# A change to a kernel

A Trainium2 kernel in raw Bass for eight cores. Each change is traced through the code before it is run; then its result is given, and at the end why.

## The inputs

From the reference program:

~~~python
kernel_name = 'mk_recurrent_d1_jaxref_2048_fd1d37'
def setup_inputs(seed: int = 0):
    np.random.seed(seed)
    _w = jnp.asarray
    def _L0_attn_setup():
        import jax, jax.numpy as jnp
        import numpy as np
        N_EMBD = 2048
        N_Q_HEAD = 16
        N_KV_HEADS = 4
        HEAD_SIZE = N_EMBD // N_Q_HEAD
        GROUP = N_Q_HEAD // N_KV_HEADS
        ROPE_BASE = 10000.0
        def apply_rope(x, seq_offset=0):
            B, H, T, D = x.shape
            half = D // 2
            inv_freq = 1.0 / ROPE_BASE ** (jnp.arange(0, half, dtype=jnp.float32) / half)
            pos = jnp.arange(seq_offset, seq_offset + T, dtype=jnp.float32)
            ang = pos[:, None] * inv_freq[None, :]
            cos = jnp.cos(ang)[None, None].astype(x.dtype)
            sin = jnp.sin(ang)[None, None].astype(x.dtype)
            x1, x2 = (x[..., :half], x[..., half:])
            return jnp.concatenate([x1 * cos - x2 * sin, x2 * cos + x1 * sin], axis=-1)
        key = jax.random.key(seed)
        k0, k1, k2, k3, k4 = jax.random.split(key, 5)
        B, T = (4, 2048)
        s = 1.0 / np.sqrt(N_EMBD)
        x = jax.random.normal(k0, (B, T, N_EMBD), dtype=jnp.float32)
        Wq = jax.random.normal(k1, (N_Q_HEAD * HEAD_SIZE, N_EMBD), dtype=jnp.float32) * s
        Wk = jax.random.normal(k2, (N_KV_HEADS * HEAD_SIZE, N_EMBD), dtype=jnp.float32) * s
        Wv = jax.random.normal(k3, (N_KV_HEADS * HEAD_SIZE, N_EMBD), dtype=jnp.float32) * s
        Wp = jax.random.normal(k4, (N_EMBD, N_Q_HEAD * HEAD_SIZE), dtype=jnp.float32) * s
        return {'x': x, 'Wq': Wq, 'Wk': Wk, 'Wv': Wv, 'Wp': Wp}
    _L0_attn_in = _L0_attn_setup()
    def _L0_ffn_setup():
        import jax, jax.numpy as jnp
        import numpy as np
        ZERO_POINT = 128.0
        def _dequant(wq, scale):
            return (wq.astype(jnp.float32) - ZERO_POINT) * scale[:, None]
        key = jax.random.key(seed)
        ks = jax.random.split(key, 7)
        H, I = (2048, 8192)
        B, S = (2, 2048)
        hidden_state = jax.random.normal(ks[0], (B, S, H), dtype=jnp.float32)
        gate_w = jax.random.randint(ks[1], (I, H), 0, 256, dtype=jnp.int32)
        up_w = jax.random.randint(ks[2], (I, H), 0, 256, dtype=jnp.int32)
        down_w = jax.random.randint(ks[3], (H, I), 0, 256, dtype=jnp.int32)
        gate_scale = jax.random.uniform(ks[4], (I,), dtype=jnp.float32) * 0.02
        up_scale = jax.random.uniform(ks[5], (I,), dtype=jnp.float32) * 0.02
        down_scale = jax.random.uniform(ks[6], (H,), dtype=jnp.float32) * 0.02
        return {'hidden_state': hidden_state, 'gate_w': gate_w, 'gate_scale': gate_scale, 'up_w': up_w, 'up_scale': up_scale, 'down_w': down_w, 'down_scale': down_scale}
    _L0_ffn_in = _L0_ffn_setup()
    _d = {
        "L0_attn_x": _L0_attn_in["x"],
        "L0_attn_Wq": _L0_attn_in["Wq"],
        "L0_attn_Wk": _L0_attn_in["Wk"],
        "L0_attn_Wv": _L0_attn_in["Wv"],
        "L0_attn_Wp": _L0_attn_in["Wp"],
        "L0_ffn_gate_w": _L0_ffn_in["gate_w"],
        "L0_ffn_gate_scale": _L0_ffn_in["gate_scale"],
        "L0_ffn_up_w": _L0_ffn_in["up_w"],
        "L0_ffn_up_scale": _L0_ffn_in["up_scale"],
        "L0_ffn_down_w": _L0_ffn_in["down_w"],
        "L0_ffn_down_scale": _L0_ffn_in["down_scale"],
    }
    _x0 = _d["L0_attn_x"]
    _d["L0_attn_x"] = jax.random.normal(jax.random.fold_in(jax.random.key(seed), 1), (8, 2048, 2048), dtype=_x0.dtype)
    del _x0
    return _d
~~~

## The kernel

This version passes the check below. Parts that the changes do not touch are left out, as marked.

~~~python
import numpy as np
from contextlib import ExitStack
import concourse.bass as bass
import concourse.mybir as mybir
from concourse.bass_utils import run_bass_kernel_spmd
from concourse.alu_op_type import AluOpType as OP
F32 = mybir.dt.float32
BF16 = mybir.dt.bfloat16
I32 = mybir.dt.int32
AF = mybir.ActivationFunctionType
AX = mybir.AxisListType.X
T = 2048
CD = 2048
FI = 8192
NT = 16
NCC = 16
NIC = 64
NU = 256
NP = NU // 2
SC = float(1.0 / np.sqrt(128.0))
KB = 1024
SEM_NAMES = (
    ["cst", "msk", "tab", "a_st", "a_mv", "a_sd", "a_rc", "a_mb", "a_xn", "a_tp", "a_ev",
     "kv_mm", "rp", "v_ev", "q_mm", "wv_ld", "prep", "t_sum", "kt_ld", "v_ld",
# ... lines 25 to 31 stand in the diff
    + [f"wq_ld{r}" for r in range(2)] + [f"w_ld{r}" for r in range(2)]
    + [f"qp_ld{r}" for r in range(2)] + [f"y_st{r}" for r in range(2)]
# ... lines 34 to 41 stand in the diff
    return g, tt, h4, 128 * (tt + 1)
def chunks(u):
    s = unit(u)[3]
# ... lines 45 to 50 left out
NS = 128
F16 = mybir.dt.float16
YORD = [0, 1, 2, 3]
CJOBS = ([(cb, jc) for cb in range(4) for jc in YORD[0:2]]
         + [(cb, jc) for jc in YORD[2:4] for cb in range(4)]
         + [(cb, jc) for cq in range(1, 4) for jc in YORD for cb in range(4 * cq, 4 * cq + 4)])
CBANK = [5, 7, 6, 0, 1, 2, 3, 4]
def y_last(jc):
    return max(p for p in range(NP) if unit(2 * p)[1] // 4 == jc)
def step(n):
    return n // 4, n // 2, n % 2, n % 4 >= 2
def early(n):
    return [] if n in (32, 64, 96) else [2 * n]
def late(n):
# ... lines 65 to 70 stand in the diff
    S = {n: es.enter_context(nc.semaphore(n)) for n in SEM_NAMES}
    def din(name, shape, dt):
        return nc.dram_tensor(name, shape, dt, kind="ExternalInput").ap()
    x_d = din("x", [T, CD], F32)
    xT_d = din("xT", [CD, T], F32)
# ... lines 76 to 81 left out
    dw_d = din("dw", [32, 128, 4096], I32)
# ... lines 83 to 85 left out
    cos_d = din("cost", [128, T], F32)
    sin_d = din("sint", [128, T], F32)
    idn_d = din("idn", [128, 128], BF16)
# ... lines 89 to 100 stand in the diff
    idh = small("idh_s", 128, F16)
    msk = small("msk_s", 128, BF16)
    gs_c = small("gs_c", 64)
# ... lines 104 to 109 stand in the diff
    rc = [small(f"rc{r}", 1) for r in range(4)]
    mb = [small(f"mb{r}", 1) for r in range(4)]
    nm2 = [small(f"nm2_{r}", 2) for r in range(4)]
    nm = [small(f"nm{r}", 1) for r in range(4)]
    ls2 = [small(f"ls2_{r}", 2) for r in range(4)]
    ls = [small(f"ls{r}", 1) for r in range(4)]
    rl = [small(f"rl{r}", 1) for r in range(4)]
    def at(name, kb, cols, dt):
        with ExitStack() as tmp:
            if kb:
                tmp.enter_context(nc.sbuf_tensor(f"pad_{name}", [128, int(kb * KB)],
                                                 mybir.dt.uint8))
            return tmp.enter_context(nc.sbuf_tensor(name, [128, cols], dt))
    def bank(name, b, n, dt=F32):
        with ExitStack() as tmp:
            if b:
                tmp.enter_context(nc.psum_tensor(f"pad_{name}", [128, 512 * b], F32))
            return tmp.enter_context(
                nc.psum_tensor(name, [128, (512 if dt == F32 else 1024) * n], dt))
# ... lines 129 to 151 left out
    ga = [at(f"ga{r}", 144 + 2 * r, 512, F32) for r in range(8)]
    KT = at("KT", 176, T, BF16)
    V = at("V", 180, NT * 128, BF16)
    s1 = [at(f"s1_{r}", 184 + 2 * r, 512, F32) for r in range(2)]
    s5 = at("s5", 188, 512, F32)
    rr = at("rr", 190, 512, F32)
    qq = at("qq", 192, 512, F32)
    hs = [at(f"hs{r}", (194, 195, 196, 197, 200, 202, 203, 204)[r], 512, BF16) for r in range(8)]
    qp = [at(f"qp{r}", 198 + r, 512, BF16) for r in range(2)]
    ys = [at(f"ys{r}", 201 + 0.5 * r, 256, BF16) for r in range(2)]
    wp = [at(f"wp{r}", (160, 164, 168, 172, 144, 148, 152, 156)[r], 2048, BF16)
# ... lines 163 to 174 stand in the diff
    o_ps = bank("o_ps", 4, 1)
    X_ps = bank("X_ps", 5, 1)
# ... lines 177 to 184 stand in the diff
        return YC[jc][:, hd * 512:hd * 512 + 512]
    def sync_program(e):
        for tt in range(NT):
# ... lines 188 to 193 left out
        for q in range(64):
            h, jc = q // 4, q % 4
            e.wait_ge(S["rp"], 4 * (16 + q + 1))
            e.dma_start(q_scr[h // 4, :, 4 * jc:4 * jc + 4, h % 4, :],
                        qst[jc][:].rearrange("p (a t) -> p a t", a=4)
                        ).then_inc(S[f"q_st{jc}"], 16)
# ... lines 200 to 207 left out
        for n in range(NS):
# ... lines 209 to 214 left out
            if n in (32, 64, 96):
                load_kt(e, n // 32)
# ... lines 217 to 232 stand in the diff
        store_y(e, NS - 1)
# ... lines 234 to 269 stand in the diff
            e.wait_ge(S["s_mm"], CH0[4 * (b - 1)])
        if b == 0:
# ... lines 272 to 283 left out
    def transpose_p(e, u):
        g, tt, h4, s = unit(u)
# ... lines 286 to 291 left out
                :, 0:tt + 1, (u % 2) * 128:(u % 2) * 128 + 128],
            E[u % 2][:, 0:s]).then_inc(S[f"tr{u % 4}"], 16)
# ... lines 294 to 326 stand in the diff
            e.wait_ge(S[f"xld{t}"], 16)
            e.dma_start(wk[j][:], wk_d[j]).then_inc(S[f"wk_ld{j}"], 16)
# ... lines 329 to 339 left out
        for n in range(NS):
# ... lines 341 to 353 left out
            e.tensor_tensor(qq[:], qq[:], s5[:], OP.add).then_inc(S["c22"], 1)
# ... lines 355 to 357 left out
        e.wait_ge(S["hh"], 4 * 64)
        e.wait_ge(S["c_mm"], 8)
# ... lines 360 to 379 stand in the diff
        e.dma_start(wq[h % 2][:], wq_d[h]).then_inc(S[f"wq_ld{h % 2}"], 16)
    def load_wp(e, cb):
        e.dma_start(wp[cb % 8][:], wp_d[cb]).then_inc(S[f"wp_ld{cb % 8}"], 16)
    def load_w(e, mt):
        e.dma_start(raw[mt % 2][:], (uw_d if mt % 2 else gw_d)[mt // 2]
                    ).then_inc(S[f"w_ld{mt % 2}"], 16)
    def t_sum(e, i, dst, x, y):
        if i > 1:
            e.wait_ge(S["t_sum"], i - 1)
        e.tensor_tensor(dst, x, y, OP.subtract).then_inc(S["t_sum"], 1)
# ... lines 390 to 409 left out
    def ln_tail(e, tt):
# ... lines 411 to 415 left out
        e.scalar_tensor_tensor(mb[tt % 4][:], mv[tt % 4][:, 0:1], -1.0, rc[tt % 4][:],
                               OP.mult, OP.mult).then_inc(S["a_mb"], 1)
    def rope(e, i, ps, jc, dst, scale):
        a, b = t1[i % 2], t2[i % 2]
        c0, c1 = jc * 512, jc * 512 + 512
        e.wait_ge(S[f"cos_ld{jc}"], 32)
        if i >= 2:
            e.wait_ge(S["rp"], 4 * (i - 1))
        e.scalar_tensor_tensor(a[:], ps[:], scale, cos_b[:, c0:c1], OP.mult, OP.mult
                               ).then_inc(S["rp"], 1)
        e.scalar_tensor_tensor(b[0:64, :], ps[64:128, :], scale, sin_b[64:128, c0:c1],
                               OP.mult, OP.mult).then_inc(S["rp"], 1)
        e.scalar_tensor_tensor(b[64:128, :], ps[0:64, :], scale, sin_b[0:64, c0:c1],
                               OP.mult, OP.mult).then_inc(S["rp"], 1)
        e.wait_ge(S["rp"], 4 * i + 3)
        e.tensor_tensor(dst, a[:], b[:], OP.add).then_inc(S["rp"], 1)
    def w_sub(e, mt):
        e.wait_ge(S[f"w_ld{mt % 2}"], 16 * (mt // 2 + 1))
        e.tensor_scalar(raw[mt % 2][:], raw[mt % 2][:], -128.0, None, OP.add
                        ).then_inc(S["w_sub"], 1)
    def w_sums(e, mt, first):
        w, z = raw[mt % 2], ws[mt % 2]
        a11, a12, a21, a22 = (w[:, i * 1024:i * 1024 + 1024] for i in range(4))
        z1, z2, z3, z4 = (z[:, i * 1024:i * 1024 + 1024] for i in range(4))
        e.wait_ge(S["w_sub"], mt + 1)
        if first:
            if mt >= 2:
                e.wait_ge(S["p3"], 2 * (mt - 1))
            e.tensor_tensor(z1, a21, a22, OP.add).then_inc(S["w_sum"], 1)
            e.wait_ge(S["w_sum"], 4 * mt + 1)
            e.tensor_tensor(z2, z1, a11, OP.subtract).then_inc(S["w_sum"], 1)
        else:
            e.tensor_tensor(z3, a11, a21, OP.subtract).then_inc(S["w_sum"], 1)
            e.wait_ge(S["w_sum"], 4 * mt + 2)
            e.tensor_tensor(z4, a12, z2, OP.subtract).then_inc(S["w_sum"], 1)
    def row_max(e, u):
# ... lines 452 to 459 left out
        if len(ch) == 2:
            e.wait_ge(S["mx"], CH0[u + 1])
            e.tensor_tensor(nm[u % 4][:], nm2[u % 4][:, 0:1], nm2[u % 4][:, 1:2],
                            OP.min).then_inc(S["nmin"], 1)
    def normalise(e, u):
        ch, s = chunks(u), unit(u)[3]
        e.wait_ge(S["ex"], CH0[u + 1])
        if len(ch) == 2:
            e.tensor_tensor(ls[u % 4][:], ls2[u % 4][:, 0:1], ls2[u % 4][:, 1:2],
                            OP.add).then_inc(S["lsum"], 1)
# ... lines 470 to 474 left out
        e.tensor_scalar(E[u % 2][:, 0:s], E[u % 2][:, 0:s], rl[u % 4][:], None,
                        OP.mult).then_inc(S["nrm"], 1)
    def h_part(e, n, i, src):
        k2, mt, half, up = step(n)
# ... lines 479 to 491 stand in the diff
            ln_tail(e, tt)
        for c in range(4):
# ... lines 494 to 522 left out
        for n in range(NS):
            k2, mt, half, up = step(n)
# ... lines 525 to 529 left out
            e.tensor_tensor(rr[:], Y_ps[:], s1[n % 2][:], OP.add).then_inc(S["r"], 1)
# ... lines 531 to 538 left out
            e.tensor_tensor(qq[:], Y_ps[:], s1[n % 2][:], OP.add).then_inc(S["q"], 1)
# ... lines 540 to 548 left out
            e.tensor_tensor(rr[:], Z_ps[:], rr[:], OP.add).then_inc(S["c12"], 1)
# ... lines 550 to 553 left out
            e.tensor_tensor(s1[n % 2][:], Y_ps[:], s1[n % 2][:], OP.add
                            ).then_inc(S["c21"], 1)
            if up:
                e.wait_ge(S["c12"], n + 1)
                h_part(e, n, 2, rr)
            if more:
                if half:
# ... lines 561 to 603 stand in the diff
            e.wait_ge(S["a_rc"], tt - 3)
        e.activation(sd[tt % 4][:], mv[tt % 4][:, 1:2], AF.Sqrt, bias=eps_c[:], scale=1.0
                     ).then_inc(S["a_sd"], 1)
    def ln_apply(e, tt):
# ... lines 608 to 610 left out
        e.activation(xnb[tt % 2][:], xr[tt % 4][:], AF.Identity, bias=mb[tt % 4][:],
                     scale=rc[tt % 4][:]).then_inc(S["a_xn"], 1)
    def xnT_evict(e, tt):
        e.wait_ge(S["a_tp"], tt + 1)
        e.activation(XC[tt // 4][:].rearrange("p (c t) -> p c t", c=NCC)[
                         :, :, (tt % 4) * 128:(tt % 4 + 1) * 128],
                     tp[tt % 2][:].rearrange("p (c t) -> p c t", c=NCC),
                     AF.Identity).then_inc(S["a_ev"], 1)
    def v_evict(e, tt):
# ... lines 620 to 623 left out
        e.activation(vst[i][:], jb[i][:], AF.Identity).then_inc(S["v_ev"], 1)
    def kv_store(e, c, i):
        e.wait_ge(S["rp"], 4 * (4 * c + i + 1))
# ... lines 627 to 637 left out
    def y_evict(e, p):
# ... lines 639 to 641 left out
        e.activation(ys[p % 2][:], o_ps[:, 0:256], AF.Identity).then_inc(S["y_ev"], 1)
    def exps(e, u):
# ... lines 644 to 652 left out
        for i, (a, b) in enumerate(ch):
            e.activation(E[u % 2][:, a:b], sc[(CH0[u] + i) % 2][:, 0:b - a], AF.Exp,
                         bias=nm[u % 4][:], accum_out=ls2[u % 4][:, i:i + 1]
                         ).then_inc(S["ex"], 1)
    def gate_part(e, n, i, src):
        k2, mt, half, up = step(n)
        if k2 >= 1:
            e.wait_ge(S["hh"], 4 * (2 * (k2 - 1) + half) + i + 1)
        k = 2 * k2 + h_place(i)[0]
        e.activation(ga[4 * half + i][:], src[:], AF.Silu, scale=gs_c[:, k:k + 1]
                     ).then_inc(S["ga"], 1)
    def scalar_program(e):
        e.dma_start(idh[:], idh_d).then_inc(S["cst"], 16)
        cos_load(e, 0)
        e.dma_start(gs_c[:], gs_d).then_inc(S["tab"], 16)
        e.dma_start(us_c[:], us_d).then_inc(S["tab"], 16)
# ... lines 669 to 675 stand in the diff
            if tt >= 1:
                xnT_evict(e, tt - 1)
# ... lines 678 to 680 left out
        for c in range(4):
            t0 = 4 * c + 4
            if t0 < NT:
                ln_sqrt(e, t0 + 1)
                xnT_evict(e, t0)
# ... lines 686 to 708 left out
        for n in range(NS):
            k2, mt, half, up = step(n)
# ... lines 711 to 713 left out
            e.activation(s1[n % 2][:], X_ps[:], AF.Identity).then_inc(S["s1"], 1)
# ... lines 715 to 720 left out
            e.activation(s5[:], Z_ps[:], AF.Identity).then_inc(S["s5"], 1)
# ... lines 722 to 738 left out
            if not up:
                e.wait_ge(S["c21"], n + 1)
                gate_part(e, n, 3, s1[n % 2])
        exps(e, 2 * NS - 1)
        y_evict(e, NP - 1)
        for j, (cb, jc) in enumerate(CJOBS):
# ... lines 745 to 768 stand in the diff
            e.wait_ge(S["a_ev"], tt - 1)
        for cc in range(NCC):
# ... lines 771 to 773 left out
    def rows_job(e, dst, w, jc, done):
        for cc in range(NCC):
            i = e.matmul(dst[:], w[:, cc * 128:(cc + 1) * 128], xcol(cc, jc * 512, 512),
                         start=(cc == 0), stop=(cc == NCC - 1))
        i.then_inc(done, 1)
# ... lines 779 to 786 left out
    def v_job(e, c, i):
        tt = 4 * c + i
        if tt == 0:
            e.wait_ge(S["wv_ld"], 64)
        e.wait_ge(S["rp"], 4 * tt + 3)
# ... lines 792 to 795 left out
    def product(e, ps, w, blk, x, first, done):
# ... lines 797 to 800 left out
        i.then_inc(done, 1)
    def scores(e, u):
        g, tt, h4, s = unit(u)
# ... lines 804 to 808 left out
        for i, (a, b) in enumerate(chunks(u)):
# ... lines 810 to 812 left out
            for c0 in range(a, b, 512):
                c1 = min(c0 + 512, b)
# ... lines 815 to 820 left out
    def pv(e, p):
        g, tt, h4, s = unit(2 * p)
# ... lines 823 to 834 left out
    def proj_job(e, j):
        cb, jc = CJOBS[j]
        e.wait_ge(S[f"wp_ld{cb % 8}"], 16 * (cb // 8 + 1))
        if cb == 0:
            e.wait_ge(S[f"yc_ld{jc}"], 16)
        if j >= 8:
            e.wait_ge(S["c_ev"], j - 7)
        elif j == 0:
            piece_read(e, NS - 1, 0)
        elif j == 1:
            e.wait_ge(S["c12"], NS)
        elif j == 2:
            e.wait_ge(S["c21"], NS)
        elif j <= 6:
            e.wait_ge(S["ex"], CH0[NU])
        else:
            e.wait_ge(S["y_ev"], NP)
        for hd in range(NCC):
# ... lines 853 to 866 stand in the diff
            x_transposes(e, tt)
        for c in range(4):
# ... lines 869 to 876 left out
        for q in range(64):
            h, jc = q // 4, q % 4
# ... lines 879 to 882 left out
            else:
                e.wait_ge(S["rp"], 4 * (16 + q - 4) + 3)
            rows_job(e, jb[q % 4], wq[h % 2], jc, S["q_mm"])
        e.wait_ge(S["rp"], 4 * 80)
        e.wait_ge(S["msk"], 32)
        for n in range(NS):
            k2, mt, half, up = step(n)
# ... lines 890 to 892 left out
            e.wait_ge(S["w_sub"], mt + 1)
# ... lines 894 to 896 left out
            e.wait_ge(S["w_sum"], 4 * mt + 2)
# ... lines 898 to 903 left out
            e.wait_ge(S["w_sum"], 4 * mt + 3)
# ... lines 905 to 908 left out
            e.wait_ge(S["w_sum"], 4 * mt + 4)
            e.wait_ge(S["s5"], n + 1)
            product(e, Z_ps, z, 3, x["B22"], False, S["p3"])
            e.wait_ge(S["q"], n + 1)
            product(e, Y_ps, w, 3, x["T4"], False, S["p4"])
# ... lines 914 to 916 left out
                scores(e, u)
        for j in range(64):
# ... lines 919 to 945 stand in the diff
            sync_program(e)
        @block.gpsimd
# ... lines 948 to 960 left out
def _consts():
# ... lines 962 to 968 left out
    idh = (ii == jj).astype(np.float16)
    msk = np.where(jj > ii, -1e30, 0.0).astype(ml_dtypes.bfloat16)
    return (np.ascontiguousarray(cos.astype(np.float32)),
            np.ascontiguousarray(sin.astype(np.float32)),
            np.ascontiguousarray(idn), np.ascontiguousarray(idh), np.ascontiguousarray(msk))
def _slabs(w, rows, dt):
    w = np.asarray(w, dt)
    o, i = w.shape
    w = w.reshape(o // rows, rows, i // 128, 128).transpose(0, 3, 2, 1)
    return np.ascontiguousarray(w).reshape(o // rows, 128, (i // 128) * rows)
# ... lines 979 to 987 stand in the diff
           L0_ffn_down_w, L0_ffn_down_scale):
    x = np.ascontiguousarray(np.asarray(L0_attn_x, dtype=np.float32))
    cosf, sinf, idn, idh, msk = _consts()
    common = {
        "wq": _slabs(L0_attn_Wq, 128, np.float32),
        "wk": _slabs(L0_attn_Wk, 128, np.float32),
        "wv": _slabs(L0_attn_Wv, 512, np.float32).reshape(128, 8192),
# ... lines 995 to 1001 stand in the diff
            np.asarray(L0_ffn_up_scale, np.float32).reshape(64, 128).T),
        "ds": np.ascontiguousarray(
            np.asarray(L0_ffn_down_scale, np.float32).reshape(16, 128).T),
        "cost": cosf, "sint": sinf, "idn": idn, "idh": idh, "msk": msk,
    }
    in_maps = [dict(common, x=np.ascontiguousarray(x[b]),
                    xT=np.ascontiguousarray(x[b].T)) for b in range(8)]
# ... lines 1009 to 1017 left out
~~~

## The check

Each version is built for the chip and then run in the instruction-level simulator with its race detector on. The run must end, and the outputs must be finite and agree with the reference within bounds. A version can fail by a data race, a semaphore race, a deadlock, NaN or inf, wrong values, a read of memory that it has not written, or a refusal by the build. The simulator fills memory that was never written with NaN and refuses most reads of bytes that still belong to an earlier tile.

## Change 1, to the kernel above

~~~diff
--- before.py
+++ after.py
@@ -25,7 +25,9 @@
      "p1", "p2", "p3", "p4", "p5", "p6", "p7", "w_sub", "w_sum",
      "s1", "s5", "r", "q", "c22", "c12", "c21", "ga", "hh",
      "s_mm", "pv_mm", "mx", "nmin", "ex", "lsum", "rcl", "nrm", "y_ev",
-     "c_mm", "c_ev", "d_mm", "d_grp", "d_sub", "e_g", "e_sg", "e_o"]
+     "h_t", "c_mm", "c_ev", "d_mm", "d_sub", "d_sum",
+     "d_y1", "d_xa", "d_x1", "d_z1", "d_y2", "d_x2", "d_z2", "d_y3",
+     "e_g", "e_sg", "e_o0", "e_o1"]
     + [f"xld{r}" for r in range(4)] + [f"wk_ld{r}" for r in range(4)]
     + [f"cos_ld{r}" for r in range(4)] + [f"q_st{r}" for r in range(4)]
     + [f"k_st{r}" for r in range(4)] + [f"v_st{r}" for r in range(4)]
@@ -34,8 +36,8 @@
     + [f"yc_ld{r}" for r in range(4)]
     + [f"tr{r}" for r in range(4)] + [f"h_st{r}" for r in range(8)]
     + [f"wp_ld{r}" for r in range(8)] + [f"s_st{r}" for r in range(4)]
-    + [f"hT_ld{r}" for r in range(8)] + [f"wd_ld{r}" for r in range(4)]
-    + [f"xs_ld{r}" for r in range(4)] + [f"o_st{r}" for r in range(4)]
+    + [f"tb_ld{r}" for r in range(11)] + [f"wd_ld{r}" for r in range(3)]
+    + [f"xs_ld{r}" for r in range(2)] + [f"o_st{r}" for r in range(4)]
 )
 def unit(u):
     g, tt, h4 = u // 64, (u % 64) // 4, u % 4
@@ -65,6 +67,19 @@
     return [2 * n, 2 * n + 1] if n in (32, 64, 96) else [2 * n + 1]
 def h_place(i):
     return ((0, 0), (1, 1), (0, 1), (1, 0))[i]
+ND = 64
+HBLK = {"T2": 0, "B11": 1, "T1": 2, "T3": 3, "B21": 4, "B22": 5, "T4": 6}
+HSLOT = {"B11": 0, "B22": 1, "B21": 3, "T1": 0, "T3": 2, "T2": 1, "T4": 3}
+NTB = 11
+def dstep(d):
+    return d // 32, (d // 8) % 4, d % 8
+PARTS = {d: [] for d in range(ND + 1)}
+for _i, _qs in enumerate([[0], [1], [2], [3], [4], [5], [6], [7, 8], [9, 10], [11, 12],
+                          [13, 14], [15]]):
+    PARTS[25 + _i] += [(0, _q) for _q in _qs]
+for _i, _qs in enumerate([[0, 1], [2], [3, 4], [5], [6, 7], [8], [9, 10],
+                          [11, 12, 13, 14, 15]]):
+    PARTS[57 + _i] += [(1, _q) for _q in _qs]
 def build_program():
     nc = bass.Bass("TRN2", target_bir_lowering=False)
     es = ExitStack()
@@ -89,12 +104,12 @@
     idh_d = din("idh", [128, 128], F16)
     msk_d = din("msk", [128, 128], BF16)
     out_d = nc.dram_tensor("out", [CD, T], F32, kind="ExternalOutput").ap()
-    h_scr = nc.dram_tensor("h_scr", [FI, T], BF16, kind="Internal").ap()
+    h_scr = nc.dram_tensor("h_scr", [2, 4, 7, 128, 4096], BF16, kind="Internal").ap()
     s_scr = nc.dram_tensor("s_scr", [CD, T], BF16, kind="Internal").ap()
     k_scr = nc.dram_tensor("k_scr", [4, 128, T], BF16, kind="Internal").ap()
     v_scr = nc.dram_tensor("v_scr", [4, 128, NT, 128], BF16, kind="Internal").ap()
     q_scr = nc.dram_tensor("q_scr", [4, 128, NT, 4, 128], BF16, kind="Internal").ap()
-    y_scr = nc.dram_tensor("y_scr", [4, 128, 16, 512], BF16, kind="Internal").ap()
+    y_scr = nc.dram_tensor("y_scr", [4, 16, 128, 512], BF16, kind="Internal").ap()
     def small(name, cols, dt=F32):
         return es.enter_context(nc.sbuf_tensor(name, [128, cols], dt))
     idn = small("idn_s", 128, BF16)
@@ -104,6 +119,7 @@
     us_c = small("us_c", 64)
     ds_c = small("ds_c", 16)
     eps_c = small("eps_c", 1)
+    zp_c = small("zp_c", 1)
     st = [small(f"st{r}", 24) for r in range(2)]
     mv = [small(f"mv{r}", 2) for r in range(4)]
     sd = [small(f"sd{r}", 1) for r in range(4)]
@@ -163,12 +179,14 @@
           for r in range(8)]
     sst = [at(f"sst{r}", 184 + r, 512, BF16) for r in range(4)]
     YC = [at(f"YC{c}", (64, 80, 32, 96)[YORD.index(c)], 8192, BF16) for c in range(4)]
-    hT = at("hT", 0, NIC * 1024, BF16)
-    wd = [at(f"wd{r}", (128, 140, 148, 156)[r], 4096, BF16) for r in range(4)]
-    xs = [at(f"xs{r}", 164 + 4 * r, 1024, F32) for r in range(4)]
-    sv = [at(f"sv{r}", 180 + 2 * r, 1024, BF16) for r in range(4)]
-    gg = [at(f"gg{r}", 188 + 2 * r, 512, F32) for r in range(4)]
-    oo = [at(f"oo{r}", 196 + 2 * r, 512, F32) for r in range(4)]
+    TR = [at(f"TR{r}", (0, 8, 16, 24, 48, 56, 112, 120, 196, 32, 40)[r], 4096, BF16)
+          for r in range(NTB)]
+    wd = [at(f"wd{r}", (128, 176, 160)[r], 4096, F16) for r in range(3)]
+    wz = [at(f"wz{r}", (136, 168)[r], 4096, F16) for r in range(2)]
+    acc = [at(f"acc{r}", 64 + 4 * r if r < 12 else 144 + 4 * (r - 12), 1024, F32)
+           for r in range(16)]
+    sv = [at(f"sv{r}", 184 + 2 * r, 1024, BF16) for r in range(2)]
+    xs = [at(f"xs{r}", 188 + 4 * r, 1024, F32) for r in range(2)]
     tp = [bank(f"tp{r}", 2 * r, 2, F16) for r in range(2)]
     jb = [bank(f"jb{r}", 4 + r, 1) for r in range(4)]
     sc = [bank(f"sc{r}", 2 * r, 2) for r in range(2)]
@@ -177,8 +195,9 @@
     Y_ps = bank("Y_ps", 6, 1)
     Z_ps = bank("Z_ps", 7, 1)
     c_ps = [bank(f"c_ps{r}", r, 1) for r in range(8)]
-    d_ps = [bank(f"d_ps{r}", r, 1) for r in range(8)]
-    hT3 = hT[:].rearrange("p (i t) -> p i t", i=NIC)
+    DY = [bank(f"DY{r}", (5, 0)[r], 1) for r in range(2)]
+    DX = [bank(f"DX{r}", (7, 1)[r], 1) for r in range(2)]
+    DZ = [bank(f"DZ{r}", (6, 2)[r], 1) for r in range(2)]
     def xcol(cc, t0, n):
         return XC[t0 // 512][:, cc * 512 + t0 % 512:cc * 512 + t0 % 512 + n]
     def y_col(hd, jc):
@@ -217,16 +236,19 @@
             if n >= 2:
                 store_y(e, n - 2)
             if n >= 1 and step(n - 1)[3]:
-                for i in range(4):
-                    store_h(e, n - 1, i)
+                for blk in ("B11", "B22", "B21"):
+                    store_h(e, n - 1, blk)
+            if n >= 5 and n % 4 in (1, 2):
+                for blk in ("T1", "T3", "T2", "T4"):
+                    store_h(e, n - 3, blk)
             if n in (32, 64, 96):
                 load_v(e, n // 32)
             if early(n):
                 transpose_p(e, 2 * n)
         transpose_p(e, 2 * NS - 1)
         store_y(e, NS - 2)
-        for i in range(4):
-            store_h(e, NS - 1, i)
+        for blk in ("B11", "B22", "B21"):
+            store_h(e, NS - 1, blk)
         e.wait_ge(S["p4"], NS)
         if y_last(YORD[2]) < NS - 1:
             load_yc(e, YORD[2])
@@ -234,36 +256,24 @@
         if y_last(YORD[2]) == NS - 1:
             load_yc(e, YORD[2])
         load_yc(e, YORD[3])
+        for n in (NS - 2, NS - 1):
+            for blk in ("T1", "T3", "T2", "T4"):
+                store_h(e, n, blk)
         for r in range(8):
-            e.wait_ge(S[f"h_st{r}"], 16 * 32)
+            e.wait_ge(S[f"h_st{r}"], 16 * (32 if r % 4 == 2 else 64))
         e.wait_ge(S["c_mm"], 16)
-        for ig in (0, 1, 3, 7):
-            load_hT(e, 0, ig)
-        e.wait_ge(S["c_mm"], 52)
-        load_hT(e, 0, 4)
-        e.wait_ge(S["c_mm"], 60)
-        load_hT(e, 0, 2)
-        load_hT(e, 0, 5)
+        for b in range(9):
+            load_tb(e, b)
         e.wait_ge(S["c_mm"], 64)
-        load_hT(e, 0, 6)
-        for r in range(4):
-            e.wait_ge(S[f"s_st{r}"], 16 * 16)
-        for n in range(8):
-            half, st4 = n // 4, n % 4
-            for hl in range(4):
-                hb = 4 * st4 + hl
-                if n > 0:
-                    e.wait_ge(S["e_o"], 8 * (n - 1) + 2 * hl + 2)
-                e.dma_start(xs[hl][:], xT_d[hb * 128:(hb + 1) * 128,
-                                            half * 1024:(half + 1) * 1024]
-                            ).then_inc(S[f"xs_ld{hl}"], 16)
-                e.dma_start(sv[hl][:], s_scr[hb * 128:(hb + 1) * 128,
-                                             half * 1024:(half + 1) * 1024]
-                            ).then_inc(S[f"xs_ld{hl}"], 16)
-            if n == 3:
-                for ig in range(8):
-                    piece_used(e, 24 + ig)
-                    load_hT(e, 1, ig)
+        for b in range(9, 56):
+            if b >= NTB:
+                ph, j = (b - NTB) // 7, (b - NTB) % 7
+                e.wait_ge(S["d_mm"], 7 * (8 * ph + 7) + j + 1)
+            load_tb(e, b)
+    def load_tb(e, b):
+        ph = b // 7
+        e.dma_start(TR[b % NTB][:], h_scr[ph // 4, ph % 4, b % 7]
+                    ).then_inc(S[f"tb_ld{b % NTB}"], 16)
     def load_qp(e, b):
         g, tt = b // 16, b % 16
         if b >= 2:
@@ -294,33 +304,26 @@
     def store_y(e, p):
         g, tt, h4, s = unit(2 * p)
         e.wait_ge(S["y_ev"], p + 1)
-        e.dma_start(y_scr[tt // 4, :, 4 * g + h4:4 * g + h4 + 2,
-                          (tt % 4) * 128:(tt % 4) * 128 + 128],
+        e.dma_start(y_scr[tt // 4, 4 * g + h4:4 * g + h4 + 2, :,
+                          (tt % 4) * 128:(tt % 4) * 128 + 128].rearrange("h p t -> p h t"),
                     ys[p % 2][:].rearrange("p (h t) -> p h t", h=2)
                     ).then_inc(S[f"y_st{p % 2}"], 16)
     def load_yc(e, jc):
         e.wait_ge(S["y_st0"], 16 * (y_last(jc) // 2 + 1))
         e.wait_ge(S["y_st1"], 16 * (y_last(jc) // 2 + 1))
-        e.dma_start(YC[jc][:], y_scr[jc].rearrange("p h t -> p (h t)")
+        e.dma_start(YC[jc][:].rearrange("p (h t) -> p h t", h=16),
+                    y_scr[jc].rearrange("h p t -> p h t")
                     ).then_inc(S[f"yc_ld{jc}"], 16)
-    def store_h(e, n, i):
+    def store_h(e, n, blk):
         k2, mt, half, up = step(n)
-        il, tl = h_place(i)
-        k, jc, b = 2 * k2 + il, 2 * half + tl, 2 * k2 + half
-        e.wait_ge(S["hh"], 4 * b + i + 1)
-        e.dma_start(h_scr[k * 128:(k + 1) * 128, jc * 512:(jc + 1) * 512],
+        b, i = 2 * k2 + half, HSLOT[blk]
+        if blk[0] == "B":
+            e.wait_ge(S["hh"], 4 * b + i + 1)
+        else:
+            e.wait_ge(S["h_t"], 4 * b + ("T1", "T3", "T2", "T4").index(blk) + 1)
+        kk = k2 % 8
+        e.dma_start(h_scr[half, k2 // 8, HBLK[blk], :, kk * 512:kk * 512 + 512],
                     hs[4 * half + i][:]).then_inc(S[f"h_st{4 * half + i}"], 16)
-    def piece_used(e, q):
-        n, ig = q // 8, q % 8
-        if ig < 7:
-            e.wait_ge(S["d_grp"], 7 * n + ig + 1)
-        else:
-            e.wait_ge(S["d_mm"], 8 * n + 8)
-    def load_hT(e, half, ig):
-        e.dma_start(hT3[:, 8 * ig:8 * ig + 8, :],
-                    h_scr[ig * 1024:(ig + 1) * 1024, half * 1024:(half + 1) * 1024]
-                    .rearrange("(i p) t -> p i t", p=128)
-                    ).then_inc(S[f"hT_ld{ig}"], 16)
     def gpsimd_program(e):
         for j in range(4):
             t = (1, 2, 3, 3)[j]
@@ -360,20 +363,54 @@
         for cb in range(4, 8):
             load_wp(e, cb)
         e.wait_ge(S["pv_mm"], NP)
-        e.dma_start(wd[0][:], dw_d[0]).then_inc(S["wd_ld0"], 16)
+        load_wd(e, 0)
         e.wait_ge(S["c_mm"], 16)
         for cb in range(8, 12):
             load_wp(e, cb)
+        load_wd(e, 1)
         e.wait_ge(S["c_mm"], 32)
         for cb in range(12, 16):
             load_wp(e, cb)
-        e.wait_ge(S["c_mm"], 64)
-        for q in range(1, 64):
-            if q >= 4:
-                piece_used(e, q - 4)
-            e.dma_start(wd[q % 4][:], dw_d[q % 32]).then_inc(S[f"wd_ld{q % 4}"], 16)
+        e.wait_ge(S["c_mm"], 48)
+        load_wd(e, 2)
+        for d in range(ND):
+            if 1 <= d and d + 2 < ND:
+                e.wait_ge(S["d_mm"], 7 * d)
+                load_wd(e, d + 2)
+            for half, q in PARTS[d + 1]:
+                load_xs(e, half, q)
+            for half, q in PARTS[d]:
+                if on_pool(half, q):
+                    add_x(e, half, q)
+        for half, q in PARTS[ND]:
+            if on_pool(half, q):
+                add_x(e, half, q)
         for r in range(4):
-            e.wait_ge(S[f"o_st{r}"], 16 * 16)
+            e.wait_ge(S[f"o_st{r}"], 16 * 8)
+    def load_wd(e, d):
+        e.dma_start(wd[d % 3][:], dw_d[d % 32]).then_inc(S[f"wd_ld{d % 3}"], 16)
+    def part_done(e, g):
+        e.wait_ge(S[f"e_o{g % 2}"], g // 2 + 1)
+    def load_xs(e, half, q):
+        g = 16 * half + q
+        if g >= 2:
+            part_done(e, g - 2)
+        else:
+            for r in range(4):
+                e.wait_ge(S[f"s_st{r}"], 16 * 16)
+        e.dma_start(xs[g % 2][:], xT_d[q * 128:(q + 1) * 128,
+                                       half * 1024:(half + 1) * 1024]
+                    ).then_inc(S[f"xs_ld{g % 2}"], 16)
+        e.dma_start(sv[g % 2][:], s_scr[q * 128:(q + 1) * 128,
+                                        half * 1024:(half + 1) * 1024]
+                    ).then_inc(S[f"xs_ld{g % 2}"], 16)
+    def on_pool(half, q):
+        return half == 1 and q % 2 == 1
+    def add_x(e, half, q):
+        g = 16 * half + q
+        e.wait_ge(S["e_sg"], g + 1)
+        e.tensor_tensor(acc[q][:], acc[q][:], xs[g % 2][:], OP.add
+                        ).then_inc(S[f"e_o{g % 2}"], 1)
     def load_wq(e, h):
         if h >= 2:
             e.wait_ge(S["q_mm"], 4 * (h - 1))
@@ -479,13 +516,29 @@
         b, k = 2 * k2 + half, 2 * k2 + h_place(i)[0]
         e.wait_ge(S["ga"], 4 * b + i + 1)
         if k2 >= 1:
-            e.wait_ge(S[f"h_st{4 * half + i}"], 16 * k2)
+            e.wait_ge(S[f"h_st{4 * half + i}"], 16 * k2 * (1 if i == 2 else 2))
         e.scalar_tensor_tensor(hs[4 * half + i][:], src[:], us_c[:, k:k + 1], ga[4 * half + i][:],
                                OP.mult, OP.mult).then_inc(S["hh"], 1)
+    def h_diffs(e, n):
+        k2, mt, half, up = step(n)
+        b = 2 * k2 + half
+        b11, b22, b12, b21 = (hs[4 * half + i] for i in range(4))
+        e.wait_ge(S["hh"], 4 * b + 4)
+        e.wait_ge(S[f"h_st{4 * half}"], 16 * (2 * k2 + 1))
+        e.tensor_tensor(b11[:], b12[:], b11[:], OP.subtract).then_inc(S["h_t"], 1)
+        e.wait_ge(S["h_t"], 4 * b + 1)
+        e.tensor_tensor(b12[:], b22[:], b12[:], OP.subtract).then_inc(S["h_t"], 1)
+        e.wait_ge(S["h_t"], 4 * b + 2)
+        e.wait_ge(S[f"h_st{4 * half + 1}"], 16 * (2 * k2 + 1))
+        e.tensor_tensor(b22[:], b22[:], b11[:], OP.subtract).then_inc(S["h_t"], 1)
+        e.wait_ge(S["h_t"], 4 * b + 3)
+        e.wait_ge(S[f"h_st{4 * half + 3}"], 16 * (2 * k2 + 1))
+        e.tensor_tensor(b21[:], b21[:], b22[:], OP.subtract).then_inc(S["h_t"], 1)
     def piece_read(e, n, i):
         k2, mt, half, up = step(n)
         e.wait_ge(S["hh" if up else "ga"], 4 * (2 * k2 + half) + i + 1)
     def vector_program(e):
+        e.memset(zp_c[:], -128.0).then_inc(S["prep"], 1)
         e.memset(eps_c[:], 1e-5).then_inc(S["prep"], 1)
         for tt in range(5):
             ln_head(e, tt)
@@ -561,43 +614,101 @@
                     w_sums(e, mt + 1, False)
                 else:
                     w_sub(e, mt + 1)
+            if n >= 4 and n % 4 < 2:
+                h_diffs(e, n - 2)
+            if n == NS - 1:
+                h_diffs(e, n - 1)
             for u in late(n):
                 row_max(e, u)
             if up:
                 e.wait_ge(S["c21"], n + 1)
                 h_part(e, n, 3, s1[n % 2])
         normalise(e, 2 * NS - 1)
+        h_diffs(e, NS - 1)
         for j, (cb, jc) in enumerate(CJOBS):
             e.wait_ge(S["c_mm"], j + 1)
             if j >= 4:
                 e.wait_ge(S[f"s_st{j % 4}"], 16 * (j // 4))
             e.tensor_copy(sst[j % 4][:], c_ps[CBANK[j % 8]][:]).then_inc(S["c_ev"], 1)
             if j == 60:
-                sub_d(e, 0)
-        sub_d(e, 1)
-        for q in range(64):
-            n, ig = q // 8, q % 8
-            if q + 2 < 64:
-                sub_d(e, q + 2)
-            if ig == 7:
-                for b in range(8):
-                    combine(e, 8 * n + b)
-    def sub_d(e, q):
-        e.wait_ge(S[f"wd_ld{q % 4}"], 16 * (q // 4 + 1))
-        e.tensor_scalar(wd[q % 4][:], wd[q % 4][:], -128.0, None, OP.add
-                        ).then_inc(S["d_sub"], 1)
-    def combine(e, i):
-        n, b = i // 8, i % 8
-        hl, jl = b // 2, b % 2
-        e.wait_ge(S["e_g"], i + 1)
-        e.wait_ge(S[f"xs_ld{hl}"], 32 * (n + 1))
-        if i >= 4:
-            e.wait_ge(S[f"o_st{i % 4}"], 16 * (i // 4))
-        e.tensor_tensor(oo[i % 4][:], gg[i % 4][:], sv[hl][:, jl * 512:jl * 512 + 512],
-                        OP.mult).then_inc(S["e_sg"], 1)
-        e.wait_ge(S["e_sg"], i + 1)
-        e.tensor_tensor(oo[i % 4][:], oo[i % 4][:], xs[hl][:, jl * 512:jl * 512 + 512],
-                        OP.add).then_inc(S["e_o"], 1)
+                d_sums(e, 0, True)
+                d_sums(e, 0, False)
+        for d in range(ND):
+            half, ph, rp = dstep(d)
+            c1, c2 = acc[2 * rp], acc[2 * rp + 1]
+            y, x, z = DY[d % 2], DX[d % 2], DZ[d % 2]
+            if ph:
+                e.wait_ge(S["d_mm"], 7 * d + 1)
+                e.wait_ge(S["d_z2"], d - 7)
+                e.tensor_tensor(c1[:, 512:1024], y[:], c1[:, 512:1024], OP.add
+                                ).then_inc(S["d_y1"], 1)
+            e.wait_ge(S["d_mm"], 7 * d + 2)
+            e.wait_ge(S["d_y1"], d + 1)
+            if ph == 0:
+                e.wait_ge(S["d_x1"], d + 1)
+            e.tensor_tensor(c1[:, 512:1024], x[:], c1[:, 512:1024], OP.add
+                            ).then_inc(S["d_xa"], 1)
+            if ph:
+                e.wait_ge(S["d_y2"], d - 7)
+                e.wait_ge(S["d_y3"], d - 7)
+                e.tensor_tensor(c2[:].rearrange("p (b t) -> p b t", b=2),
+                                x[:, None, :].to_broadcast([128, 2, 512]),
+                                c2[:].rearrange("p (b t) -> p b t", b=2), OP.add
+                                ).then_inc(S["d_x1"], 1)
+            e.wait_ge(S["d_mm"], 7 * d + 3)
+            e.wait_ge(S["d_x1"], d + 1)
+            e.tensor_tensor(c2[:, 512:1024], z[:], c2[:, 512:1024], OP.add
+                            ).then_inc(S["d_z1"], 1)
+            e.wait_ge(S["d_mm"], 7 * d + 4)
+            e.wait_ge(S["d_z1"], d + 1)
+            e.tensor_tensor(c2[:, 512:1024], y[:], c2[:, 512:1024], OP.add
+                            ).then_inc(S["d_y2"], 1)
+            if d + 1 < ND:
+                d_sums(e, d + 1, True)
+            if ph:
+                e.wait_ge(S["d_mm"], 7 * d + 5)
+                e.wait_ge(S["d_x2"], d - 7)
+                e.tensor_tensor(c1[:, 0:512], x[:], c1[:, 0:512], OP.add
+                                ).then_inc(S["d_x2"], 1)
+            if d + 1 < ND:
+                d_sums(e, d + 1, False)
+            e.wait_ge(S["d_mm"], 7 * d + 6)
+            e.wait_ge(S["d_xa"], d + 1)
+            e.tensor_tensor(c1[:, 512:1024], z[:], c1[:, 512:1024], OP.add
+                            ).then_inc(S["d_z2"], 1)
+            e.wait_ge(S["d_mm"], 7 * d + 7)
+            e.wait_ge(S["d_x1"], d + 1)
+            e.tensor_tensor(c2[:, 0:512], y[:], c2[:, 0:512], OP.add
+                            ).then_inc(S["d_y3"], 1)
+            for part in PARTS[d]:
+                combine(e, *part)
+        for part in PARTS[ND]:
+            combine(e, *part)
+    def d_sums(e, d, first):
+        w, z = wd[d % 3], wz[d % 2]
+        a11, a12, a21, a22 = (w[:, i * 1024:i * 1024 + 1024] for i in range(4))
+        z1, z2, z3, z4 = (z[:, i * 1024:i * 1024 + 1024] for i in range(4))
+        e.wait_ge(S["d_sub"], d + 1)
+        if first:
+            if d >= 2:
+                e.wait_ge(S["d_mm"], 7 * (d - 2) + 6)
+            elif d == 1:
+                e.wait_ge(S["c_mm"], 64)
+            e.tensor_tensor(z1, a21, a22, OP.add).then_inc(S["d_sum"], 1)
+            e.wait_ge(S["d_sum"], 4 * d + 1)
+            e.tensor_tensor(z2, z1, a11, OP.subtract).then_inc(S["d_sum"], 1)
+        else:
+            e.tensor_tensor(z3, a11, a21, OP.subtract).then_inc(S["d_sum"], 1)
+            e.wait_ge(S["d_sum"], 4 * d + 2)
+            e.tensor_tensor(z4, a12, z2, OP.subtract).then_inc(S["d_sum"], 1)
+    def combine(e, half, q):
+        g = 16 * half + q
+        e.wait_ge(S["e_g"], g + 1)
+        e.wait_ge(S[f"xs_ld{g % 2}"], 32 * (g // 2 + 1))
+        e.tensor_tensor(acc[q][:], acc[q][:], sv[g % 2][:], OP.mult
+                        ).then_inc(S["e_sg"], 1)
+        if not on_pool(half, q):
+            add_x(e, half, q)
     def ln_sqrt(e, tt):
         e.wait_ge(S["a_mv"], tt + 1)
         if tt >= 4:
@@ -669,7 +780,7 @@
         e.dma_start(ds_c[:], ds_d).then_inc(S["tab"], 16)
         e.dma_start(idn[:], idn_d).then_inc(S["msk"], 16)
         e.dma_start(msk[:], msk_d).then_inc(S["msk"], 16)
-        e.wait_ge(S["prep"], 1)
+        e.wait_ge(S["prep"], 2)
         for tt in range(4):
             ln_sqrt(e, tt)
             ln_apply(e, tt)
@@ -745,24 +856,55 @@
             e.wait_ge(S["c_ev"], j + 1)
             e.dma_start(s_scr[cb * 128:(cb + 1) * 128, jc * 512:(jc + 1) * 512],
                         sst[j % 4][:]).then_inc(S[f"s_st{j % 4}"], 16)
-        for i in range(64):
-            n, b = i // 8, i % 8
-            hb = 4 * (n % 4) + b // 2
-            e.wait_ge(S["d_mm"], i + 1)
-            if i >= 4:
-                e.wait_ge(S["e_sg"], i - 3)
-            e.activation(gg[i % 4][:], d_ps[b][:], AF.Silu, scale=ds_c[:, hb:hb + 1]
+            if j == 48:
+                sub_d(e, 0)
+        for d in range(ND):
+            half, ph, rp = dstep(d)
+            c1, c2 = acc[2 * rp], acc[2 * rp + 1]
+            y, x = DY[d % 2], DX[d % 2]
+            if ph == 0:
+                e.wait_ge(S["d_mm"], 7 * d + 1)
+                if half:
+                    e.wait_ge(S[f"o_st{2 * rp % 4}"], 16 * (2 * rp // 4 + 1))
+                e.activation(c1[:, 512:1024], y[:], AF.Identity).then_inc(S["d_y1"], 1)
+                e.wait_ge(S["d_mm"], 7 * d + 2)
+                if half:
+                    e.wait_ge(S[f"o_st{(2 * rp + 1) % 4}"], 16 * ((2 * rp + 1) // 4 + 1))
+                e.activation(c2[:].rearrange("p (b t) -> p b t", b=2),
+                             x[:, None, :].to_broadcast([128, 2, 512]), AF.Identity
+                             ).then_inc(S["d_x1"], 1)
+            if d >= 1 and dstep(d - 1)[1] == 3:
+                silus(e, d - 1)
+            if d + 1 < ND:
+                sub_d(e, d + 1)
+            if ph == 0:
+                e.wait_ge(S["d_mm"], 7 * d + 5)
+                e.activation(c1[:, 0:512], x[:], AF.Identity).then_inc(S["d_x2"], 1)
+            if d >= 1:
+                for part in PARTS[d - 1]:
+                    out_store(e, *part)
+        silus(e, ND - 1)
+        for part in PARTS[ND - 1] + PARTS[ND]:
+            out_store(e, *part)
+    def sub_d(e, d):
+        e.wait_ge(S[f"wd_ld{d % 3}"], 16 * (d // 3 + 1))
+        e.activation(wd[d % 3][:], wd[d % 3][:], AF.Identity, bias=zp_c[:], scale=1.0
+                     ).then_inc(S["d_sub"], 1)
+    def silus(e, d):
+        half, ph, rp = dstep(d)
+        for i, done in ((0, ("d_x2", "d_z2")), (1, ("d_y2", "d_y3"))):
+            q = 2 * rp + i
+            for sem in done:
+                e.wait_ge(S[sem], d + 1)
+            e.activation(acc[q][:], acc[q][:], AF.Silu, scale=ds_c[:, q:q + 1]
                          ).then_inc(S["e_g"], 1)
-            if i >= 2:
-                out_store(e, i - 2)
-        out_store(e, 62)
-        out_store(e, 63)
-    def out_store(e, i):
-        n, b = i // 8, i % 8
-        hb, t0 = 4 * (n % 4) + b // 2, (n // 4) * 1024 + (b % 2) * 512
-        e.wait_ge(S["e_o"], i + 1)
-        e.dma_start(out_d[hb * 128:(hb + 1) * 128, t0:t0 + 512], oo[i % 4][:]
-                    ).then_inc(S[f"o_st{i % 4}"], 16)
+    def out_store(e, half, q):
+        g = 16 * half + q
+        part_done(e, g)
+        if g >= 4:
+            e.wait_ge(S[f"o_st{g % 4}"], 16 * (g // 4))
+        e.dma_start(out_d[q * 128:(q + 1) * 128, half * 1024:(half + 1) * 1024], acc[q][:]
+                    ).then_inc(S[f"o_st{g % 4}"], 16)
     def x_transposes(e, tt):
         e.wait_ge(S["a_xn"], tt + 1)
         if tt >= 2:
@@ -853,14 +995,20 @@
             m = e.matmul(c_ps[CBANK[j % 8]][:], wp[cb % 8][:, hd * 128:(hd + 1) * 128],
                          y_col(hd, jc), start=(hd == 0), stop=(hd == NCC - 1))
         m.then_inc(S["c_mm"], 1)
-    def down_mm(e, q, il, b):
-        n, ig = q // 8, q % 8
-        hl, jl = b // 2, b % 2
-        ic = 8 * ig + il
-        return e.matmul(d_ps[b][:], wd[q % 4][:, il * 512 + hl * 128:
-                                              il * 512 + hl * 128 + 128],
-                        hT[:, ic * 1024 + jl * 512:ic * 1024 + jl * 512 + 512],
-                        start=(ic == 0), stop=(ic == NIC - 1))
+    def down_product(e, d, ps, w, blk, h, first):
+        tb = 7 * (d // 8) + HBLK[h]
+        if d % 8 == 0:
+            e.wait_ge(S[f"tb_ld{tb % NTB}"], 16 * (tb // NTB + 1))
+        for kk in range(8):
+            i = e.matmul(ps[:], w[:, blk * 1024 + kk * 128:blk * 1024 + kk * 128 + 128],
+                         TR[tb % NTB][:, kk * 512:kk * 512 + 512],
+                         start=(first and kk == 0), stop=(kk == 7), skip_group_check=True)
+        i.then_inc(S["d_mm"], 1)
+    def bank_free(e, d, sem, b):
+        if d >= 2:
+            e.wait_ge(S[sem], d - 1)
+        else:
+            e.wait_ge(S["c_ev"], 57 + 3 * d + b)
     def tensor_program(e):
         e.wait_ge(S["cst"], 16)
         for tt in range(4):
@@ -919,27 +1067,27 @@
             if j == 3:
                 pv(e, NP - 1)
             proj_job(e, j)
-        for q in range(64):
-            n, ig = q // 8, q % 8
-            e.wait_ge(S["d_sub"], q + 1)
-            e.wait_ge(S[f"hT_ld{ig}"], 16 * (n // 4 + 1))
-            if ig in (0, 7):
-                for b in range(8):
-                    if ig == 0 and n == 0:
-                        e.wait_ge(S["c_ev"], 56 + CBANK.index(b) + 1)
-                    elif ig == 0:
-                        e.wait_ge(S["e_g"], 8 * (n - 1) + b + 1)
-                    for il in range(8):
-                        m = down_mm(e, q, il, b)
-                    if ig == 7:
-                        m.then_inc(S["d_mm"], 1)
-                if ig == 0:
-                    m.then_inc(S["d_grp"], 1)
-            else:
-                for il in range(8):
-                    for b in range(8):
-                        m = down_mm(e, q, il, b)
-                m.then_inc(S["d_grp"], 1)
+        for d in range(ND):
+            w, z = wd[d % 3], wz[d % 2]
+            y, x, zp = DY[d % 2], DX[d % 2], DZ[d % 2]
+            e.wait_ge(S["d_sum"], 4 * d + 2)
+            bank_free(e, d, "d_y3", 0)
+            down_product(e, d, y, z, 1, "T2", True)
+            bank_free(e, d, "d_x2", 1)
+            down_product(e, d, x, w, 0, "B11", True)
+            bank_free(e, d, "d_z2", 2)
+            down_product(e, d, zp, z, 0, "T1", True)
+            e.wait_ge(S["d_sum"], 4 * d + 3)
+            e.wait_ge(S["d_y1"], d + 1)
+            down_product(e, d, y, z, 2, "T3", False)
+            e.wait_ge(S["d_xa"], d + 1)
+            e.wait_ge(S["d_x1"], d + 1)
+            down_product(e, d, x, w, 1, "B21", False)
+            e.wait_ge(S["d_sum"], 4 * d + 4)
+            e.wait_ge(S["d_z1"], d + 1)
+            down_product(e, d, zp, z, 3, "B22", False)
+            e.wait_ge(S["d_y2"], d + 1)
+            down_product(e, d, y, w, 3, "T4", False)
     with nc.Block() as block:
         @block.sync
         def _(e):
@@ -979,9 +1127,9 @@
 def _pairs(w):
     w = np.asarray(w, np.int32).reshape(32, 2, 128, 2, 8, 128).transpose(0, 5, 1, 3, 4, 2)
     return np.ascontiguousarray(w).reshape(32, 128, 4096)
-def _pieces(w):
-    w = np.asarray(w, np.int32).reshape(4, 512, 8, 8, 128).transpose(0, 2, 4, 3, 1)
-    return np.ascontiguousarray(w).reshape(32, 128, 4096)
+def _down(w):
+    w = np.asarray(w, np.int32).reshape(8, 2, 128, 4, 8, 2, 128)
+    return np.ascontiguousarray(w.transpose(3, 0, 6, 1, 5, 4, 2)).reshape(32, 128, 4096)
 _NC_CACHE = [None]
 def kernel(L0_attn_x, L0_attn_Wq, L0_attn_Wk, L0_attn_Wv, L0_attn_Wp,
            L0_ffn_gate_w, L0_ffn_gate_scale, L0_ffn_up_w, L0_ffn_up_scale,
@@ -995,7 +1143,7 @@
         "wp": _slabs(L0_attn_Wp, 128, np.float32),
         "gw": _pairs(L0_ffn_gate_w),
         "uw": _pairs(L0_ffn_up_w),
-        "dw": _pieces(L0_ffn_down_w),
+        "dw": _down(L0_ffn_down_w),
         "gs": np.ascontiguousarray(
             np.asarray(L0_ffn_gate_scale, np.float32).reshape(64, 128).T),
         "us": np.ascontiguousarray(
~~~

### Trace

1. The diff, hunk by hunk.
 - Semaphores: `h_t`, `d_sum`, eight `d_*`, `e_o0/1`, 11 `tb_ld`, 3 `wd_ld`, 2 `xs_ld`.
 - Helpers `dstep`, `PARTS`, `HBLK`, `HSLOT`; `h_scr` becomes [2,4,7,128,4096]; `y_scr` is re-laid; `zp_c` is added.
 - SBUF: `TR`, `wd`, `wz`, `acc`, `sv`, `xs`. PSUM: `DY` 5/0, `DX` 7/1, `DZ` 6/2.
 - Sync: `store_h` by block, `load_tb`. Pool: `load_wd`, `load_xs`, `add_x`.
 - Vector: `h_diffs`, `d_sums`, accumulation into `acc`, `combine`.
 - Scalar: `sub_d`, first-phase copies, `silus`, `out_store`. Tensor: `down_product`. Host: `_down`.

2. SBUF map in KiB: `TR` 0-32, 48-64, 112-128, 196-204, 32-48; `acc` 64-112 and 144-160; `wd` 128-136, 176-184, 160-168; `wz` 136-144, 168-176; `sv` 184-188; `xs` 188-196. Nothing overlaps. `load_wd(e, 2)` lands on wp0/wp1 after `c_mm` 48, when jobs 32..47 (cb 8..11) have ended. `wz[1]` covers wp2/wp3 and waits `c_mm` 64. TR8 lies on hs/ys. Every `h_st` total is awaited first, and the `y_st` waits in `load_yc` reach 16*64. TR9/TR10 lie on YC2 and follow `c_mm` 64.

3. `h_st` counts: hs0 gets B11 and T1, hs1 gets B22 and T2, hs3 gets B21 and T4, hs2 only T3. Over k2 = 0..31 that is 64, 64, 64 and 32 stores, matching `32 if r % 4 == 2 else 64`. `h_part` waits for 32*k2 or 16*k2, and `h_diffs` for 16*(2*k2+1), which is the B store. Each store on a slot is issued after the previous one completed, so no count is ambiguous.

4. Can `h_diffs` block the loop? Vector at n=4 runs `h_diffs(2)`, which needs the B stores that sync issues at n=3; at n=5 it runs `h_diffs(3)`, stored at sync n=4. T stores for n-3 come at n=5 and 6 and so on to 122 and 123 at n=125 and 126; 126 and 127 go in the tail. These printed dependencies give no cycle. The transposes of that loop are partly left out.

5. Algebra: T1=B12-B11, T3=B22-B12, T2=B22-T1, T4=B21-T2; S1=a21+a22, S2=S1-a11, S3=a11-a21, S4=a12-S2. Y holds S2T2, then adds S3T3, then a22T4; X holds a11B11, then adds a12B21; Z holds S1T1, then adds S4B22. c1's right half receives S2T2 + a11B11 + (S1T1+S4B22), which is C12. c2's left receives a11B11 plus the final Y, which is C21; its right gives C22. `_down` yields ph, rp, partition, ri, il, kk, out, matching `blk * 1024 + kk * 128`. BF16 rounding of the T blocks adds some error, but it is not a wrong formula.

6. PSUM reuse: job 56 evicts bank 5, job 57 bank 7, job 58 bank 6, and jobs 59..61 banks 0, 1, 2; `57 + 3 * d + b` matches for d = 0 and 1. Later trips wait `d_y3`, `d_x2`, `d_z2` >= d-1, the last reader of step d-2. A new group into a bank starts with `start=True` on its first matmul; as the Trainium skill's PSUM page states, that clears the bits, and later matmuls without it accumulate.

7. `d_x2` is raised by scalar for ph 0 and by vector otherwise. Could vector's d=8 increment overtake scalar's d=7 one? Vector issues `d_sums(9, True)` earlier in its d=8 step, which waits `d_sub` 10. Scalar issues `sub_d(9)` after its d=7 `d_x2` activation, and the skill's PSUM page calls the ScalarE queue strict FIFO. At d=31 to 32, `silus(31)` waits `d_x2` 32 first. That suspicion closes. `d_y1` and `d_x1` are ordered through the PE waits at each step.

8. `TR` reuse: b=11 waits `d_mm` 50, the last T2 product of phase 0 (d=7, j=0). Tile 11 is B21 of phase 1, needed at d=8. It closes. `wd` reuse: at d Pool waits 7*d and loads d+2 into the slot of d-1, whose last reader has ended.

9. `acc` reuse at half 1: d=35 needs q=6 and q=7 stored. `out_store` for q=7 (PARTS[32]) is issued at the end of scalar d=33, before d=35. d=39 needs q=15, issued at scalar d=37. It closes.

10. The residual buffers have two slots, and `load_xs` waits `part_done(e, g - 2)`, i.e. `e_o{g % 2}` >= (g-2)//2+1. In half 0 every add is on vector. At Pool d=26 g=2 waits `e_o0` 1 from vector d=25; at d=32 g=9 and 10 wait for g=7 and 8 from vector d=32. These proceed. By the end of half 0 `e_o1` is 8 (g = 1,3,..,15).

11. In half 1, `on_pool` is true for odd q, so odd g are added by Pool itself. PARTS[57]=[0,1], 58=[2], 59=[3,4], 60=[5]. Pool's trip order is `load_wd`, then loads of `PARTS[d + 1]`, then adds of `PARTS[d]`.
 - d=56: loads g=16 and 17; both waits are met by g=14 and 15.
 - d=57: loads g=18 after g=16 (vector), then adds g=17; `e_o1` = 9.
 - d=58: loads g=19, whose wait is `e_o1` >= 17//2+1 = 9, met; loads g=20 after g=18. PARTS[58] holds no Pool part.
 - d=59: loads PARTS[60], g=21, so `part_done(19)` waits `e_o1` >= 19//2+1 = 10.

12. Who gives the tenth increment of `e_o1`? It is g=19, (1,3), on Pool, in PARTS[59]. Its `add_x` stands in the same trip d=59, after the load loop. Vector's `combine` skips `add_x` when `on_pool` holds, and every odd g of half 1 is Pool's. Pool therefore waits for an instruction later in its own stream, and `e_o1` stays at 9.

13. Consequence: Pool never reaches d=60, so `load_wd(62)` is never issued and scalar's `sub_d(62)` waits for ever. Scalar's store of g=19 waits on `e_o1` 10 as well. No other engine can release it.

14. Weighing: the memory map, counts, algebra and bank waits traced here hold; BF16 differencing is only a precision risk, and the Trainium skill does not say whether an F16 stationary against a BF16 moving operand is refused. The self-wait in step 12 follows from constants and is met on every schedule. The forecast is a hang late in the down projection, near d=59.

Verdict before the run: it deadlocks (chance of passing: 3 in 100).

### Result

The version deadlocked.

~~~text
DeadlockException: Deadlock detected!
simulate(): machine quiescent with 5 timeline(s) still parked — deadlock:
  Core 0: PL waits for an instruction of its own.
  Core 0: PL is stuck at I-3168 (EventSemaphore, just before kernel.py:401): e_o1 (Sem164) is 9 and must be >= 10. PL I-3172 (TensorTensor, kernel.py:412) would add 1, but comes 4 instructions after this wait, on the same engine; 6 more instructions would add to it.
  Core 0: DVE is stuck at I-12882 (EventSemaphore, just before kernel.py:708): xs_ld1 (Sem240) is 320 and must be >= 352. PL I-3169 (DMACopy, kernel.py:401) would add 16, but comes 1 instruction after I-3168, where PL is stuck; 11 more instructions would add to it.
  Core 0: SP is stuck at I-35732 (EventSemaphore, just after kernel.py:275): barrier_Pool_Activation_PE_DVE_SP_release (Sem97) is 0 and must be >= 1. PL I-35735 (EventSemaphore) would add 4, but comes 58 instructions after I-3168, where PL is stuck.
  Core 0: PE is stuck at I-35548 (EventSemaphore, just before kernel.py:1003): d_y1 (Sem153) is 61 and must be >= 62. DVE I-12886 (TensorTensor, kernel.py:643) would add 1, but comes 4 instructions after I-12882, where DVE is stuck; 2 more instructions would add to it.
  Core 0: ACT is stuck at I-16812 (EventSemaphore, just before kernel.py:906): e_o1 (Sem164) is 9 and must be >= 10. PL I-3172 (TensorTensor, kernel.py:412) would add 1, but comes 4 instructions after I-3168, where PL is stuck; 6 more instructions would add to it.
~~~

## Why change 1 failed

Another version passed the same check. Against the failing version:

~~~diff
--- before.py
+++ after.py
@@ -377,16 +377,21 @@
             if 1 <= d and d + 2 < ND:
                 e.wait_ge(S["d_mm"], 7 * d)
                 load_wd(e, d + 2)
-            for half, q in PARTS[d + 1]:
-                load_xs(e, half, q)
-            for half, q in PARTS[d]:
-                if on_pool(half, q):
-                    add_x(e, half, q)
-        for half, q in PARTS[ND]:
-            if on_pool(half, q):
-                add_x(e, half, q)
+            if d == 24:
+                load_xs(e, 0, 0)
+                load_xs(e, 0, 1)
+            for part in PARTS[d]:
+                pool_part(e, *part)
+        for part in PARTS[ND]:
+            pool_part(e, *part)
         for r in range(4):
             e.wait_ge(S[f"o_st{r}"], 16 * 8)
+    def pool_part(e, half, q):
+        if on_pool(half, q):
+            add_x(e, half, q)
+        g = 16 * half + q + 2
+        if g < 32:
+            load_xs(e, g // 16, g % 16)
     def load_wd(e, d):
         e.dma_start(wd[d % 3][:], dw_d[d % 32]).then_inc(S[f"wd_ld{d % 3}"], 16)
     def part_done(e, g):
~~~

Pool waits for an increment that only Pool itself issues later. In the trip d=59 its stream runs `for half, q in PARTS[d + 1]: load_xs(e, half, q)` before the loop that calls `add_x` for `PARTS[d]`. `PARTS[60]` is [(1, 5)], so g=21, and `part_done(e, g - 2)` waits for `e_o1` >= 19//2+1 = 10. By then the odd parts 1 to 15 have given 8 and g=17 has given the ninth. The tenth belongs to g=19, which is (1, 3) in `PARTS[59]`; `on_pool` gives it to Pool, and vector's `combine` skips it. Pool's add comes 4 instructions after its wait. Vector then lacks `xs_ld1` 352 (32*11, for g=21), the tensor engine lacks `d_y1` 62, and scalar's store of g=19 lacks `e_o1` 10.

The repair's `pool_part` does the add of part g first and then loads g+2, so each odd load follows the add that frees its slot. That cures the order. The rule comes from the code and the message: an instruction stream cannot pass its own unmet wait. A chip's Pool queue would hang likewise, since the count has no other source (not run).

The trace in hindsight. The forecast was right. Steps 10 to 12 decided it: the wait of g=21 for `e_o1` 10, the count of 9, and the add of g=19 behind the load loop on the same engine; the message gives the same numbers. Step 13 errs in "`load_wd(62)` is never issued and scalar's `sub_d(62)` waits for ever": `load_wd(e, d + 2)` in trip d=60 is indeed never reached, but scalar stops earlier, at the `e_o1` wait of g=19's store, which follows `sub_d(61)` in scalar trip d=60. The result settles that the build accepted the F16 with BF16 matmul left open in step 14. Step 4 rested partly on left-out lines; no stall there was reported.

To carry over. When part of a job moves to the engine that also prefetches the next job's buffer, list that engine's stream in order and check that each slot-free wait comes after its own increments that meet it.
